# A change to a kernel

A Trainium2 kernel in raw Bass. Each change is traced through the code before it is run; then its result is given, and at the end why.

## The inputs

From the reference program:

~~~python
kernel_name = 'mk_adaln_ffn_d2_seqx_r8_5ba528'
~~~

The reference program's inputs, by name, type and shape:

~~~text
x: float32 [32, 128, 128]
cond_1024: float32 [32, 128]
L0_cond_Wz: float32 [256, 128]
L0_cond_bz: float32 [128]
L0_cond_Wr: float32 [256, 128]
L0_cond_br: float32 [128]
L0_cond_Wh: float32 [256, 128]
L0_cond_bh: float32 [128]
L0_cond_Wp: float32 [128, 128]
L0_cond_bp: float32 [128]
L0_ffn_Ws1: float32 [128, 512]
L0_ffn_bs1: float32 [512]
L0_ffn_Ws2: float32 [256, 128]
L0_ffn_bs2: float32 [128]
L0_ffn_We1: float32 [12, 128, 768]
L0_ffn_be1: float32 [12, 768]
L0_ffn_We2: float32 [12, 384, 128]
L0_ffn_be2: float32 [12, 128]
L0_ffn_Wr: float32 [128, 12]
L0_ffn_br: float32 [12]
L1_cond_Wx: float32 [128, 128]
L1_cond_Wh: float32 [128, 128]
L1_cond_b: float32 [128]
L1_ffn_ln1_w: float32 [128]
L1_ffn_ln1_b: float32 [128]
L1_ffn_w1: float32 [512, 128]
L1_ffn_b1: float32 [512]
L1_ffn_ln2_w: float32 [512]
L1_ffn_ln2_b: float32 [512]
L1_ffn_w2: float32 [128, 512]
L1_ffn_b2: float32 [128]
~~~

## The kernel

This version passes the check below. Parts that the changes do not touch are left out, as marked.

~~~python
from contextlib import ExitStack
import concourse.bass as bass
from concourse import mybir
F32 = mybir.dt.float32
BF16 = mybir.dt.bfloat16
F16 = mybir.dt.float16
I32 = mybir.dt.int32
U32 = mybir.dt.uint32
ALU = mybir.AluOpType
ACT = mybir.ActivationFunctionType
AX_X = mybir.AxisListType.X
P = 128
BATCH, STEPS, D = 32, 128, 128
TOKENS = BATCH * STEPS
QUAD = 4
QUADS = STEPS // QUAD
PAIRS = QUADS // 2
E = 12
HS, HR = 2 * D, 3 * D
TAU = 1.5
HID = 512
EPS = 1e-5
MAGIC = 12582912.0
N_SLOT_TILES = 2 * TOKENS // P + E
N_SLOT_TILES += -N_SLOT_TILES % 4
N_SLOTS = N_SLOT_TILES * P
B1_AT, B2_AT = 0, E * 2 * HR
BS1_AT = B2_AT + E * D
BS2_AT = BS1_AT + 2 * HS
BR_AT = BS2_AT + D
BG_AT = BR_AT + P
N_BIAS = BG_AT + 3 * P
BIAS_ROWS = N_BIAS // P
W_SCALE = 64.0
ds = bass.ds
def valid(q, lo=0, hi=QUADS):
    return lo <= q < hi if isinstance(q, int) else True
def build(nc, x_t, x_tok, h0_t, gru_w, gru_wp, gru_bp, we1, we2, ws1, ws2, wr, bias,
          rnn_wx, rnn_wh, rnn_b, w1_t, w2_t, ln1_w, ln1_b, b1, ln2_w, ln2_b, b2, out):
    with ExitStack() as ctx:
        def sb(name, shape, dt=F32):
            return ctx.enter_context(nc.sbuf_tensor(name, shape, dt))
        def sem(name):
            return ctx.enter_context(nc.semaphore(name))
        bank = [ctx.enter_context(nc.psum_tensor(f"bank{i}", [P, 512], F32)) for i in range(8)]
        slots_in = nc.dram_tensor("slots_in", (N_SLOTS, D), F32, kind="Internal").ap()
        slots_out = nc.dram_tensor("slots_out", (N_SLOTS, D), F32, kind="Internal").ap()
        ident = sb("ident", [P, P])
        ident_b = sb("ident_b", [P, P], BF16)
        ones_b = sb("ones_b", [P, P], BF16)
        ones_f = sb("ones_f", [P, P])
        before = sb("before", [P, P], BF16)
        iota_e = sb("iota_e", [P, E])
        iota_t = sb("iota_t", [1, N_SLOT_TILES])
        zeros = sb("zeros", [P, D])
# ... lines 56 to 106 left out
        tix = [sb(f"tix{p}", [P, 8], U32) for p in range(2)]
        top_v = sb("top_v", [P, QUADS, 2])
        top_i = sb("top_i", [P, QUADS, 2])
        s_gl = sb("s_gl", [P, HS])
        s_act = sb("s_act", [P, HS])
        s_at = sb("s_at", [P, HS])
        hot = sb("hot", [P, 2, QUADS, E], BF16)
        hot_any = sb("hot_any", [P, QUADS, E], BF16)
        cnt = sb("cnt", [P, 4, E])
        ones_e = sb("ones_e", [P, E])
        ends = sb("ends", [P, E])
        base = sb("base", [P, E])
        where_e = sb("where_e", [P, QUADS, E])
        picked = sb("picked", [P, 2, QUADS, E])
        slot_f = sb("slot_f", [P, 2, QUADS])
        slot = sb("slot", [P, 2, QUADS], U32)
        past = sb("past", [1, N_SLOT_TILES, E])
        eid_f = sb("eid_f", [1, N_SLOT_TILES])
        eid_m = sb("eid_m", [1, N_SLOT_TILES])
        eid = sb("eid", [1, N_SLOT_TILES], I32)
        v_gap = sb("v_gap", [P, QUADS])
        th = sb("th", [P, QUADS])
        pick_w = sb("pick_w", [P, 2, QUADS])
        xg = [sb(f"xg{p}", [P, D]) for p in range(2)]
        xg_t = [sb(f"xg_t{p}", [P, P]) for p in range(2)]
        e_gl = [sb(f"e_gl{p}", [P, HR]) for p in range(2)]
        e_act = [sb(f"e_act{p}", [P, HR]) for p in range(2)]
# ... lines 134 to 172 left out
        l1_in = sem("l1_in")
        bias_loaded = sem("bias_loaded")
        bias_moved = sem("bias_moved")
        consts = sem("consts")
        consts_c = sem("consts_c")
        zeroed = sem("zeroed")
        w_scaled = sem("w_scaled")
        bias_chain = sem("bias_chain")
        bias_split = sem("bias_split")
        h0_in = sem("h0_in")
        w_split = sem("w_split")
        hp_ready = sem("hp_ready")
        r_gate = sem("r_gate")
# ... lines 186 to 197 left out
        h_tok_ready = sem("h_tok_ready")
        lg_done = sem("lg_done")
        lg_read = sem("lg_read")
        rt = sem("rt")
        sh_done = sem("sh_done")
        s_gelu = sem("s_gelu")
        s_act_ready = sem("s_act_ready")
        sT_done = sem("sT_done")
        s_at_ready = sem("s_at_ready")
        sy_done = sem("sy_done")
        res_ready = sem("res_ready")
        sl = sem("sl")
        th_ready = sem("th_ready")
        rank_done = sem("rank_done")
        eid_ready = sem("eid_ready")
        slot_ready = sem("slot_ready")
        pw_ready = sem("pw_ready")
        scattered = sem("scattered")
        xg_in = [sem(f"xg_in{p}") for p in range(2)]
        xgT_done = sem("xgT_done")
# ... lines 218 to 254 left out
        o_out = [sem(f"o_out{p}") for p in range(2)]
        wq = sem("wq")
        wsum_ready = sem("wsum_ready")
        wsum_done = sem("wsum_done")
        wq_ready = sem("wq_ready")
        ROUTER_STEPS = 3
        r_ps, zc_ps = bank[0:2], bank[2:4]
        t_ps, a_ps, y_ps, l_ps = bank[4], bank[5], bank[6], bank[7]
        ea_ps, eg_ps = bank[0:2], bank[2:4]
        ex_ps, et_ps, ey_ps = bank[4], bank[5], bank[6:8]
        rank_ps = bank[7]
        rx_ps = bank[0:2]
        in_ps, rt_ps, m1_ps, m2_ps, q2t_ps = bank[2], bank[3], bank[4:6], bank[6], bank[7]
        x1t_at, q1t_at = 0, 2 * P
        def z_cols(s):
            return slice(s * BATCH, (s + 1) * BATCH)
        def c_cols(s):
            return slice(P + s * BATCH, P + (s + 1) * BATCH)
# ... lines 273 to 275 left out
        def _(sp):
            first = 4 * P
            sp.dma_start(g_w[:, :, :, :], gru_w.rearrange("k (i g n) -> k i g n", i=2, g=3)).then_inc(gru_in, 16)
            sp.dma_start(xt_sb[:, 0:first], x_t[:, 0:first]).then_inc(gru_in, 16)
            sp.dma_start(bias_in[:, :], bias).then_inc(bias_loaded, 16)
            sp.dma_start(wp_sb[:, :], gru_wp).then_inc(gru_in, 16)
            sp.dma_start(bp_sb[:, :], gru_bp).then_inc(gru_in, 16)
            sp.dma_start(h_prev[:, :], h0_t).then_inc(h0_in, 16)
            sp.dma_start(r_start[:, :], h0_t).then_inc(h0_in, 16)
            sp.dma_start(ws1_sb[:, :], ws1).then_inc(ffn_in, 16)
            sp.dma_start(ws2_sb[:, :, :], ws2.rearrange("k (c n) -> k c n", c=2)).then_inc(ffn_in, 16)
            sp.dma_start(wr_sb[:, :], wr).then_inc(ffn_in, 16)
            sp.dma_start(xt_sb[:, first:TOKENS], x_t[:, first:TOKENS]).then_inc(gru_x, 16)
            sp.dma_start(res[:, :, :], x_tok.rearrange("q (i n) -> q i n", i=QUADS)).then_inc(ffn_in, 16)
            sp.wait_ge(bias_split, 3)
            for part in range(3):
                sp.dma_start(bias3[part:part + 1, :].rearrange("a (r n) -> a r n", n=P),
                             bias_p[:, part, :]).then_inc(bias_moved, 16)
            sp.dma_start(we1_sb[:, :], we1).then_inc(exp_in, 16)
            sp.dma_start(we2_sb[:, :], we2).then_inc(exp_in, 16)
            for dst, src in ((wx_sb, rnn_wx), (rwh_sb, rnn_wh), (rb_sb, rnn_b), (w1_raw, w1_t), (w2_raw, w2_t)):
                sp.dma_start(dst[:, :], src).then_inc(l1_in, 16)
            for dst, src in ((ln1w_sb, ln1_w), (ln1b_sb, ln1_b), (b1_sb, b1), (ln2w_sb, ln2_w),
                             (ln2b_sb, ln2_b), (b2_sb, b2)):
                sp.dma_start(dst[:, :], src.to_broadcast([P, src.shape[1]])).then_inc(l1_in, 16)
            sp.wait_ge(consts, 7)
            for i in range(4):
                n = N_SLOTS // 4
                sp.dma_start(slots_in[i * n:(i + 1) * n, :].rearrange("(i p) d -> p i d", p=P),
                             zeros[:, :].unsqueeze(1).to_broadcast([P, n // P, D])).then_inc(zeroed, 16)
            sp.wait_ge(scattered, 16 * 2 * QUADS)
            for p in range(2):
                sp.dma_start(xg[p][:, :], slots_in[ds(p * P, P), :]).then_inc(xg_in[p], 16)
            def expert_io(k, p):
                i = 2 * k + p
                if valid(i + 2, 0, N_SLOT_TILES):
                    sp.wait_ge(xgT_done, i + 1)
                    sp.dma_start(xg[p][:, :], slots_in[ds((i + 2) * P, P), :]).then_inc(xg_in[p], 16)
                if valid(i - 2, 0, N_SLOT_TILES):
                    sp.wait_ge(e_y_ready, i - 1)
                    sp.dma_start(slots_out[ds((i - 2) * P, P), :], e_y[p][:, :]).then_inc(e_y_out[p], 16)
            expert_io(0, 0)
            expert_io(0, 1)
            with sp.Fori(1, N_SLOT_TILES // 2 - 1) as k:
                expert_io(k, 0)
                expert_io(k, 1)
            for i in range(N_SLOT_TILES - 2, N_SLOT_TILES + 2):
                expert_io(i // 2, i % 2)
            def store(k, p):
                i = 2 * k + p
                sp.wait_ge(o_ready, i + 1)
                sp.dma_start(out[ds(i * P, P), :], o_sb[p][:, :]).then_inc(o_out[p], 16)
            with sp.Fori(0, QUADS // 2) as k:
                store(k, 0)
                store(k, 1)
            for p in range(2):
                sp.wait_ge(o_out[p], 16 * (QUADS // 2))
        @block.gpsimd
        def _(pool):
            pool.memset(ident[:, :], 0.0).then_inc(consts_c, 1)
            pool.memset(ident_b[:, :], 0.0).then_inc(consts_c, 1)
            pool.memset(before[:, :], 0.0).then_inc(consts_c, 1)
            pool.memset(ones_f[:, :], 1.0).then_inc(consts, 1)
            pool.memset(ones_b[:, :], 1.0).then_inc(consts, 1)
            pool.memset(zeros[:, :], 0.0).then_inc(consts, 1)
            pool.memset(ones_e[:, :], 1.0).then_inc(consts, 1)
            pool.wait_ge(consts_c, 3)
            for m in (ident, ident_b):
                pool.affine_select(out=m[:, :], in_=m[:, :], compare_op=ALU.not_equal, fill=1.0, base=0,
                                   pattern=[[-1, P]], channel_multiplier=1).then_inc(consts, 1)
            pool.affine_select(out=before[:, :], in_=before[:, :], compare_op=ALU.is_ge, fill=1.0, base=0,
                               pattern=[[-1, P]], channel_multiplier=1).then_inc(consts, 1)
            pool.memset(scale_row[:, :], W_SCALE).then_inc(consts, 1)
            pool.wait_ge(gru_in, 16 * 4)
            pool.tensor_scalar(gx[:, :, :], g_w[:, 0, :, :], W_SCALE, None, ALU.mult).then_inc(w_scaled, 1)
            pool.iota(iota_e[:, :], [[1, E]], base=0, channel_multiplier=0,
                      allow_small_or_imprecise_dtypes=True).then_inc(consts, 1)
            pool.iota(iota_t[:, :], [[1, N_SLOT_TILES]], base=0, channel_multiplier=0,
                      allow_small_or_imprecise_dtypes=True).then_inc(consts, 1)
            pool.wait_ge(ffn_in, 16 * 4)
            pool.tensor_scalar(ws1_sb[:, :], ws1_sb[:, :], 0.5, None, ALU.mult).then_inc(w_scaled, 1)
            pool.tensor_scalar(wr_sb[:, :], wr_sb[:, :], 0.5, None, ALU.mult).then_inc(w_scaled, 1)
            pool.wait_ge(zeroed, 64)
            pool.wait_ge(slot_ready, 1)
            pool.wait_ge(h_tok_ready, QUADS)
            for j in range(QUADS):
                for k in range(2):
                    pool.indirect_dma_start(
                        out=slots_in, out_offset=bass.IndirectOffsetOnAxis(ap=slot[:, k, j:j + 1], axis=0),
                        in_=h_tok[:, j, :], in_offset=None).then_inc(scattered, 16)
            for p in range(2):
                pool.wait_ge(e_y_out[p], 16 * (N_SLOT_TILES // 2))
            def collect(m, k):
                if (m, k) != (0, 0):
                    pool.wait_ge(gathered, 64 * m + 32 * k)
                for p in range(2):
                    pool.indirect_dma_start(
                        out=y_got[:, k, 2 * m + p, :], out_offset=None, in_=slots_out,
                        in_offset=bass.IndirectOffsetOnAxis(ap=slot[:, k, 2 * m + p:2 * m + p + 1], axis=0))\
                        .then_inc(gathered, 16)
# ... lines 376 to 379 left out
            for m in range(-1, PAIRS + 2):
                if m + 3 < PAIRS:
                    collect(m + 3, 0)
                if m + 1 < PAIRS:
                    pool.wait_ge(x1_ready, 2 * (m + 2))
                    pool.tensor_tensor(res[:, 2 * (m + 1):2 * (m + 2), :], x1[:, :, :],
                                       b2_sb[:, :].unsqueeze(1).to_broadcast([P, 2, D]), ALU.add).then_inc(x1_kept, 1)
                if 0 <= m - 2 < PAIRS:
                    for p in range(2):
# ... lines 389 to 392 left out
                if 0 <= m - 1 < PAIRS:
                    pool.wait_ge(qm1_ready, m)
                    if m >= 2:
                        pool.wait_ge(q1T_done, m - 1)
                    pool.tensor_scalar(q1[:, :, :], qm1[:, :, :], -MAGIC, 1.0, ALU.add, ALU.mult).then_inc(q1_ready, 1)
        @block.tensor
        def _(pe):
            pe.wait_ge(consts, 10)
            pe.wait_ge(gru_in, 16 * 4)
            pe.wait_ge(w_scaled, 3)
            pe.wait_ge(w_split, 7)
            pe.wait_ge(bias_moved, 48)
            def steps_of(ps, lo):
                return ps[:, lo:lo + P].rearrange("q (s b) -> q s b", s=QUAD)
# ... lines 407 to 412 left out
            def add(dst, w, v):
                return pe.matmul(dst, w, v, start=False, stop=False, skip_group_check=True)
            def add_high(dst, w, g, v):
                add(dst, w[:, 0, g, :], v[:, 0, :])
                add(dst, w[:, 1, g, :], v[:, 0, :])
            def shared_up(p, half):
                pe.matmul(a_ps[:, half * HS:(half + 1) * HS], h2[p][:, :, :], ws1_sb[:, half * HS:(half + 1) * HS],
                          start=(half == 0), stop=False, skip_group_check=True)
            def logits(p):
                pe.matmul(l_ps[:, 0:E], h2[p][:, :, :], wr_sb[:, :], start=True, stop=False)
                pe.matmul(l_ps[:, 0:E], ones_b[0:3, :], bias3[:, BR_AT:BR_AT + E], start=False,
                          stop=True).then_inc(lg_done, 1)
            def shared_bias():
                add(a_ps[:, 0:2 * HS], ones_b[0:3, :], bias3[:, BS1_AT:BS1_AT + 2 * HS]).then_inc(sh_done, 1)
            def gru_quad(k, p, last=False):
                q = 2 * k + p
                side = valid(q - 1)
# ... lines 430 to 489 left out
                    shared_down(q - 1)
            def shared_turn(j):
                pe.wait_ge(s_act_ready, j + 1)
                pe.wait_ge(h_tok_ready, j + 1)
                pe.transpose(t_ps[:, 0:P], s_act[:, 0:P], ident[:, :])
                pe.transpose(t_ps[:, P:2 * P], s_act[:, P:2 * P], ident[:, :]).then_inc(sT_done, 1)
            def shared_down(j):
                pe.wait_ge(s_at_ready, j + 1)
                if valid(j, 1):
                    pe.wait_ge(res_ready, j)
                pe.matmul(y_ps[:, 0:D], s_at[:, 0:P], ws2_sb[:, 0, :], start=True, stop=False)
                pe.matmul(y_ps[:, 0:D], s_at[:, P:2 * P], ws2_sb[:, 1, :], start=False, stop=False)
                pe.matmul(y_ps[:, 0:D], ones_b[0:3, :], bias3[:, BS2_AT:BS2_AT + D], start=False,
                          stop=True).then_inc(sy_done, 1)
            for g in range(3):
                x_part(0, 0, g)
# ... lines 506 to 516 left out
            pe.wait_ge(lg_read, QUADS - 1)
            logits(o)
            pe.wait_ge(s_act_ready, QUADS - 1)
            shared_up(o, 0)
            shared_up(o, 1)
            shared_bias()
            shared_turn(QUADS - 1)
            shared_down(QUADS - 1)
            pe.wait_ge(sl, 3)
            pe.matmul(rank_ps[:, 0:QUADS * E], before[:, :], hot_any[:, :, :], start=True, stop=False,
                      skip_group_check=True)
            for j in range(QUADS):
                n = QUADS - j
                mm = pe.matmul(rank_ps[:, (j + 1) * E:(QUADS + 1) * E].rearrange("q (n e) -> q n e", e=E), ones_b[:, :],
                               hot_any[:, j:j + 1, :].to_broadcast([P, n, E]), start=False, stop=(j == QUADS - 1),
                               skip_group_check=True)
            mm.then_inc(rank_done, 1)
            pe.wait_ge(wsum_ready, 2)
            pe.matmul(y_ps[:, 256:258], ones_f[:, :], w_abs[:, :], start=True, stop=True).then_inc(wsum_done, 1)
            pe.wait_ge(exp_in, 32)
            pe.wait_ge(eid_ready, 1)
            e_regs = [[pe.alloc_register(f"expert{n}_{p}") for p in range(2)] for n in range(2)]
            def load_experts(n, i):
                pe.load(e_regs[n], eid[0:1, ds(i, 2)])
            def expert_of(n, p):
                return pe.snap(e_regs[n][p], min_val=0, max_val=E - 1)
            def turn_in(i, p):
                pe.wait_ge(xg_in[p], 16 * (i // 2 + 1) if isinstance(i, int) else 8 * (i - p) + 16)
                pe.transpose(ex_ps[:, 0:P], xg[p][:, :], ident[:, :]).then_inc(xgT_done, 1)
            def expert(i, p, n):
                if valid(i - 2, 0, N_SLOT_TILES):
                    pe.wait_ge(e_act_ready, i - 1)
                    for c in range(3):
# ... lines 550 to 552 left out
                        if c == 1 and valid(i, 0, N_SLOT_TILES):
                            pe.wait_ge(xg_t_ready, i + 1)
                    mm.then_inc(eT_done, 1)
                elif valid(i, 0, N_SLOT_TILES):
                    pe.wait_ge(xg_t_ready, i + 1)
                if valid(i, 0, N_SLOT_TILES):
                    e = expert_of(n, p)
                    for half, ps in enumerate((eg_ps, ea_ps)):
# ... lines 561 to 563 left out
                        mm = pe.matmul(ps[p][:, 0:HR], ones_b[0:3, :], bias3[:, ds(e * (2 * HR) + (B1_AT + at), HR)],
                                       start=False, stop=True)
                        mm.then_inc(up_done, 1)
                if valid(i + 1, 0, N_SLOT_TILES):
                    turn_in(i + 1, 1 - p)
# ... lines 569 to 600 left out
            def rnn_x(p):
                pe.matmul(rx_ps[p][:, 0:P], wx_sb[:, :], x1_t[:, p, :], start=True, stop=False, skip_group_check=True)
            def turn_r(p):
                pe.transpose(rt_ps[:, p * P:(p + 1) * P], r_t[p][:, :, :], ident[:, :]).then_inc(rT_done, 1)
# ... lines 605 to 610 left out
            def up(i):
                pe.matmul(m1_ps[i][:, :], q1_t[:, i, :], w1_q[:, :], start=True, stop=True).then_inc(m1_done, 1)
# ... lines 613 to 677 left out
        def _(act):
            act.wait_ge(gru_in, 16 * 4)
            def gru_quad(k, p, last=False):
                q = 2 * k + p
                side = valid(q - 1)
                for s in range(QUAD):
                    act.wait_ge(r_gate, 4 * q + s + 1)
                    act.activation(g_r[:, :], r_ps[p][:, z_cols(s)], ACT.Tanh, scale=0.5 / W_SCALE).then_inc(r_tanhed, 1)
                    act.wait_ge(z_gate, 4 * q + s + 1)
                    act.activation(g_z[:, :], zc_ps[p][:, z_cols(s)], ACT.Tanh, scale=0.5 / W_SCALE).then_inc(z_tanhed, 1)
                    act.wait_ge(c_done, 4 * q + s + 1)
                    act.activation(g_c[:, :], zc_ps[p][:, c_cols(s)], ACT.Tanh, scale=1.0 / W_SCALE).then_inc(c_tanh, 1)
                    if s == 0 and side:
                        keep_h(q - 1)
                    if s == 1 and side:
                        shared_gelu(q - 1)
                    if s == 3 and side:
                        shared_copy(q - 1)
                if not last:
                    act.wait_ge(prop_done, q + 1)
                    act.activation(h_prev[:, :], zc_ps[p][:, prop_cols], ACT.Tanh, scale=1.0 / W_SCALE,
                                   bias=bp_sb[:, :]).then_inc(prop_tanh, 1)
            def keep_h(j):
                act.wait_ge(hT_done, j + 1)
                act.activation(h_tok[:, ds(j, 1), :].rearrange("q a n -> q (a n)"), t_ps[:, 0:P], ACT.Copy,
                               scale=0.5).then_inc(h_tok_ready, 1)
            def shared_gelu(j):
                act.wait_ge(sh_done, j + 1)
                act.activation(s_gl[:, :], a_ps[:, HS:2 * HS], ACT.Gelu).then_inc(s_gelu, 1)
            def shared_copy(j):
                act.wait_ge(sT_done, j + 1)
                act.activation(s_at[:, :], t_ps[:, 0:HS], ACT.Copy).then_inc(s_at_ready, 1)
# ... lines 710 to 713 left out
                gru_quad(k, 1)
            gru_quad(QUADS // 2 - 1, 0)
            gru_quad(QUADS // 2 - 1, 1, last=True)
            keep_h(QUADS - 1)
            shared_gelu(QUADS - 1)
            shared_copy(QUADS - 1)
            act.wait_ge(sl, 4)
            act.activation(th[:, :], v_gap[:, :], ACT.Tanh, scale=0.5).then_inc(th_ready, 1)
            def copy_in(i, p):
                act.wait_ge(xgT_done, i + 1)
                act.activation(xg_t[p][:, :], ex_ps[:, 0:P], ACT.Copy).then_inc(xg_t_ready, 1)
            def expert(k, p):
                i = 2 * k + p
# ... lines 727 to 747 left out
            def copy_x1(m):
                act.wait_ge(x1T_done, m + 1)
                act.activation(x1_t[:, :, :], in_ps[:, x1t_at:x1t_at + 2 * P].rearrange("q (a n) -> q a n", a=2),
                               ACT.Copy).then_inc(x1_t_ready, 1)
            def copy_q2(m, p):
                act.wait_ge(q2T_done, 2 * m + 2)
                act.activation(q2_t[:, p, :], q2t_ps[:, p * HID // 2:(p + 1) * HID // 2].bitcast(BF16),
                               ACT.Copy).then_inc(q2_t_ready, 1)
            def round2(m, p):
                act.wait_ge(to_int_ready, m + 3)
                act.activation(ln2[:, p, :], ln2[:, p, :], ACT.Copy, bias=MAGIC,
                               scale=to_int[:, 2 + p:3 + p]).then_inc(qm2_ready, 1)
# ... lines 760 to 813 left out
        def _(dve):
# ... lines 815 to 839 left out
            def gru_quad(k, p):
                q = 2 * k + p
                side = valid(q - 1)
                for s in range(QUAD):
                    t = 4 * q + s
                    n = 3 * t
                    if s == 0:
                        dve.wait_ge(prop_tanh, q)
                        dve.wait_ge(h_ready, t)
                        dve.tensor_scalar(h_prev_p[:, 0, :], h_prev[:, :], 2.0, None, ALU.mult).then_inc(hp_ready, 1)
                        dve.tensor_scalar(h_prev2[:, :], h_prev[:, :], 2.0, None, ALU.mult).then_inc(hp_ready, 1)
                        dve.wait_ge(hp_ready, 3 * q + 2)
                        dve.tensor_tensor(h_prev_p[:, 1, :], h_prev2[:, :], h_prev_p[:, 0, :], ALU.subtract)\
                           .then_inc(hp_ready, 1)
                    prev = h_prev2[:, :] if s == 0 else h2[p][:, s - 1, :]
                    dve.wait_ge(r_tanhed, t + 1)
                    if s > 0:
                        dve.wait_ge(h_ready, t)
                    dve.scalar_tensor_tensor(g_rh_p[:, 0, :], g_r[:, :], 1.0, prev, ALU.add, ALU.mult).then_inc(rh_ready, 1)
                    dve.scalar_tensor_tensor(g_rh[:, :], g_r[:, :], 1.0, prev, ALU.add, ALU.mult).then_inc(rh_ready, 1)
                    dve.wait_ge(rh_ready, n + 2)
                    dve.tensor_tensor(g_rh_p[:, 1, :], g_rh[:, :], g_rh_p[:, 0, :], ALU.subtract).then_inc(rh_ready, 1)
                    dve.wait_ge(z_tanhed, t + 1)
                    dve.scalar_tensor_tensor(g_na_p[:, 0, :], g_z[:, :], 1.0, prev, ALU.subtract, ALU.mult)\
                       .then_inc(na_ready, 1)
                    dve.scalar_tensor_tensor(g_na[:, :], g_z[:, :], 1.0, prev, ALU.subtract, ALU.mult).then_inc(na_ready, 1)
                    dve.wait_ge(na_ready, n + 2)
                    dve.tensor_tensor(g_na_p[:, 1, :], g_na[:, :], g_na_p[:, 0, :], ALU.subtract).then_inc(na_ready, 1)
                    if s == 1 and side:
                        router(q - 1, 1 - p, 0)
                    dve.wait_ge(c_tanh, t + 1)
                    dve.scalar_tensor_tensor(g_e_p[:, 0, :], g_z[:, :], 1.0, g_c[:, :], ALU.add, ALU.mult).then_inc(e_ready, 1)
                    dve.scalar_tensor_tensor(g_e[:, :], g_z[:, :], 1.0, g_c[:, :], ALU.add, ALU.mult).then_inc(e_ready, 1)
                    dve.wait_ge(e_ready, n + 2)
                    dve.tensor_tensor(g_e_p[:, 1, :], g_e[:, :], g_e_p[:, 0, :], ALU.subtract).then_inc(e_ready, 1)
                    if s == 0 and valid(q - 2):
                        dve.wait_ge(sh_done, q - 1)
                        dve.wait_ge(lg_done, q - 1)
                        dve.wait_ge(hT_done, q - 1)
                    dve.scalar_tensor_tensor(h2[p][:, s, :], g_na[:, :], -0.5, g_e[:, :],
                                             ALU.mult, ALU.add).then_inc(h_ready, 1)
                    if s == 1 and side:
                        router(q - 1, 1 - p, 1)
                    if s == 2 and side:
                        shared_act(q - 1)
                    if s == 0 and valid(q - 2):
                        add_shared(q - 2)
            def router(j, p, part):
                n = ROUTER_STEPS * j
                if part == 0:
                    dve.wait_ge(lg_done, j + 1)
                    dve.tensor_scalar(lg[p][:, :], l_ps[:, 0:E], 1.0 / TAU, None, ALU.mult).then_inc(lg_read, 1)
                    dve.wait_ge(lg_read, j + 1)
                    dve.tensor_copy(touched[:, 0:1], lg[p][:, 0:1])
                    dve.max(top[p][:, :], lg[p][:, :]).then_inc(rt, 1)
                else:
                    dve.wait_ge(rt, n + 1)
                    dve.tensor_copy(top_v[:, ds(j, 1), :].rearrange("q a n -> q (a n)"), top[p][:, 0:2])
                    dve.max_index(tix[p][:, :], top[p][:, :], lg[p][:, :]).then_inc(rt, 1)
                    dve.wait_ge(rt, n + 2)
                    dve.tensor_copy(top_i[:, ds(j, 1), :].rearrange("q a n -> q (a n)"), tix[p][:, 0:2]).then_inc(rt, 1)
            def shared_act(j):
                dve.wait_ge(s_gelu, j + 1)
                if valid(j, 1):
                    dve.wait_ge(sT_done, j)
                dve.tensor_tensor(s_act[:, :], a_ps[:, 0:HS], s_gl[:, :], ALU.mult).then_inc(s_act_ready, 1)
            def add_shared(j):
                dve.wait_ge(sy_done, j + 1)
                r = res[:, ds(j, 1), :].rearrange("q a n -> q (a n)")
                dve.tensor_tensor(r, r, y_ps[:, 0:D], ALU.add).then_inc(res_ready, 1)
            dve.wait_ge(ffn_in, 16 * 4)
            dve.wait_ge(h0_in, 32)
            gru_quad(0, 0)
            gru_quad(0, 1)
            with dve.Fori(1, QUADS // 2) as k:
                gru_quad(k, 0)
                gru_quad(k, 1)
            add_shared(QUADS - 2)
            router(QUADS - 1, 1, 0)
            router(QUADS - 1, 1, 1)
            shared_act(QUADS - 1)
            add_shared(QUADS - 1)
            dve.wait_ge(consts, 10)
            dve.wait_ge(rt, ROUTER_STEPS * QUADS)
            for k in range(2):
                dve.tensor_tensor(hot[:, k, :, :], iota_e[:, :].unsqueeze(1).to_broadcast([P, QUADS, E]),
                                  top_i[:, :, k:k + 1].to_broadcast([P, QUADS, E]), ALU.is_equal).then_inc(sl, 1)
            dve.wait_ge(sl, 2)
            dve.tensor_tensor(hot_any[:, :, :], hot[:, 0, :, :], hot[:, 1, :, :], ALU.add).then_inc(sl, 1)
            dve.tensor_tensor(v_gap[:, :], top_v[:, :, 0], top_v[:, :, 1], ALU.subtract).then_inc(sl, 1)
            dve.wait_ge(rank_done, 1)
            dve.tensor_scalar(cnt[:, 0, :], rank_ps[:, QUADS * E:(QUADS + 1) * E], 1.0 / P, 0.5 - 0.5 / P,
                              ALU.mult, ALU.add).then_inc(sl, 1)
            dve.wait_ge(sl, 5)
            dve.tensor_scalar(cnt[:, 1, :], cnt[:, 0, :], MAGIC, None, ALU.add).then_inc(sl, 1)
            dve.wait_ge(sl, 6)
            dve.tensor_scalar(cnt[:, 2, :], cnt[:, 1, :], MAGIC, None, ALU.subtract).then_inc(sl, 1)
            dve.wait_ge(sl, 7)
            dve.tensor_tensor_scan(ends[:, :], ones_e[:, :], cnt[:, 2, :], 0.0, ALU.mult, ALU.add).then_inc(sl, 1)
            dve.wait_ge(sl, 8)
            dve.tensor_tensor(cnt[:, 3, :], ends[:, :], cnt[:, 2, :], ALU.subtract).then_inc(sl, 1)
            dve.wait_ge(sl, 9)
            dve.tensor_scalar(base[:, :], cnt[:, 3, :], float(P), None, ALU.mult).then_inc(sl, 1)
            dve.wait_ge(sl, 10)
            dve.tensor_tensor(where_e[:, :, :], rank_ps[:, 0:QUADS * E].rearrange("q (j e) -> q j e", e=E),
                              base[:, :].unsqueeze(1).to_broadcast([P, QUADS, E]), ALU.add).then_inc(sl, 1)
            dve.wait_ge(sl, 11)
            for k in range(2):
                dve.tensor_tensor(picked[:, k, :, :], hot[:, k, :, :], where_e[:, :, :], ALU.mult).then_inc(sl, 1)
            dve.wait_ge(sl, 13)
            dve.tensor_reduce(slot_f[:, :, :], picked[:, :, :, :], AX_X, ALU.add).then_inc(sl, 1)
            dve.wait_ge(sl, 14)
            dve.tensor_copy(slot[:, :, :], slot_f[:, :, :]).then_inc(slot_ready, 1)
            dve.tensor_tensor(past[:, :, :], ends[0:1, :].unsqueeze(1).to_broadcast([1, N_SLOT_TILES, E]),
                              iota_t[:, :].unsqueeze(2).to_broadcast([1, N_SLOT_TILES, E]), ALU.is_le).then_inc(sl, 1)
            dve.wait_ge(sl, 15)
            dve.tensor_reduce(eid_f[:, :], past[:, :, :], AX_X, ALU.add).then_inc(sl, 1)
            dve.wait_ge(sl, 16)
            dve.tensor_scalar(eid_m[:, :], eid_f[:, :], float(E - 1), None, ALU.min).then_inc(sl, 1)
            dve.wait_ge(sl, 17)
            dve.tensor_copy(eid[:, :], eid_m[:, :]).then_inc(eid_ready, 1)
            dve.wait_ge(th_ready, 1)
            dve.tensor_scalar(pick_w[:, 0, :], th[:, :], 0.5, 0.5, ALU.mult, ALU.add).then_inc(pw_ready, 1)
            dve.tensor_scalar(pick_w[:, 1, :], th[:, :], -0.5, 0.5, ALU.mult, ALU.add).then_inc(pw_ready, 1)
            dve.wait_ge(l1_in, 16 * 11)
            for n, w in enumerate((w1_raw, w2_raw)):
                dve.tensor_reduce(w_abs[:, n:n + 1], w[:, :], AX_X, ALU.add, apply_absolute_value=True)\
                   .then_inc(wsum_ready, 1)
            dve.wait_ge(wsum_done, 1)
            dve.tensor_scalar(w_mean[:, :], y_ps[:, 256:258], 1.0 / (D * HID), EPS, ALU.mult, ALU.max).then_inc(wq, 1)
            dve.wait_ge(wq, 1)
            dve.reciprocal(w_inv[:, :], w_mean[:, :]).then_inc(wq, 1)
# ... lines 972 to 974 left out
            for n, (w, wq_out) in enumerate(((w1_raw, w1_q), (w2_raw, w2_q))):
                dve.wait_ge(wq, 4 + 2 * n)
                dve.tensor_scalar(wq_tmp[:, 0, :], w[:, :], w_inv[:, n:n + 1], MAGIC, ALU.mult, ALU.add).then_inc(wq, 1)
                dve.wait_ge(wq, 5 + 2 * n)
                dve.tensor_scalar(wq_tmp[:, 1, :], wq_tmp[:, 0, :], MAGIC + 1.0, MAGIC - 1.0, ALU.min, ALU.max)\
                   .then_inc(wq, 1)
                dve.wait_ge(wq, 6 + 2 * n)
                dve.tensor_scalar(wq_out[:, :], wq_tmp[:, 1, :], MAGIC, None, ALU.subtract).then_inc(wq_ready, 1)
            def expert(k, p):
                i = 2 * k + p
# ... lines 985 to 1005 left out
            def row(j):
                return res[:, ds(j, 1), :].rearrange("q a n -> q (a n)")
# ... lines 1008 to 1010 left out
                def sig(ins):
                    ins.then_inc(dv, 1)
                    done[0] += 1
                    return done[0]
                def after(n):
                    dve.wait_ge(dv, at + n)
# ... lines 1017 to 1159 left out
def kernel(**inputs):
# ... lines 1161 to 1169 left out
    def split_rows(w, parts):
        return w.reshape(parts, P, w.shape[-1]).transpose(1, 0, 2).reshape(P, -1)
# ... lines 1172 to 1200 left out
    for name, a in laid.items():
        a = np.ascontiguousarray(a)
        arrays[f"in_{name}"] = a
        args.append(nc.dram_tensor(f"in_{name}", a.shape, _mybir.dt.from_np(a.dtype), kind="ExternalInput").ap())
    args.append(nc.dram_tensor("out_0", (TOKENS, D), F32, kind="ExternalOutput").ap())
# ... lines 1206 to 1210 left out
~~~

## The check

Each version is built for the chip and then run in the instruction-level simulator with its race detector on. The run must end, and the outputs must be finite and agree with the reference within bounds. A version can fail by a data race, a semaphore race, a deadlock, NaN or inf, wrong values, a read of memory that it has not written, or a refusal by the build. The simulator fills memory that was never written with NaN and refuses most reads of bytes that still belong to an earlier tile.

## Change 1, to the kernel above

~~~diff
--- before.py
+++ after.py
@@ -23,7 +23,8 @@
 MAGIC = 12582912.0
 N_SLOT_TILES = 2 * TOKENS // P + E
 N_SLOT_TILES += -N_SLOT_TILES % 4
-N_SLOTS = N_SLOT_TILES * P
+REGION = TOKENS + P
+N_ROWS = E * REGION + P
 B1_AT, B2_AT = 0, E * 2 * HR
 BS1_AT = B2_AT + E * D
 BS2_AT = BS1_AT + 2 * HS
@@ -43,8 +44,8 @@
         def sem(name):
             return ctx.enter_context(nc.semaphore(name))
         bank = [ctx.enter_context(nc.psum_tensor(f"bank{i}", [P, 512], F32)) for i in range(8)]
-        slots_in = nc.dram_tensor("slots_in", (N_SLOTS, D), F32, kind="Internal").ap()
-        slots_out = nc.dram_tensor("slots_out", (N_SLOTS, D), F32, kind="Internal").ap()
+        slots_in = nc.dram_tensor("slots_in", (N_ROWS, D), F32, kind="Internal").ap()
+        slots_out = nc.dram_tensor("slots_out", (N_SLOT_TILES * P, D), F32, kind="Internal").ap()
         ident = sb("ident", [P, P])
         ident_b = sb("ident_b", [P, P], BF16)
         ones_b = sb("ones_b", [P, P], BF16)
@@ -110,20 +111,38 @@
         s_gl = sb("s_gl", [P, HS])
         s_act = sb("s_act", [P, HS])
         s_at = sb("s_at", [P, HS])
+        region_at = sb("region_at", [P, E])
+        acc = sb("acc", [P, E], BF16)
+        hot_q = sb("hot_q", [P, 2, E])
+        any_q = sb("any_q", [P, E], BF16)
+        where_q = sb("where_q", [P, E])
+        pick12 = sb("pick12", [P, 2, E])
+        pick6 = sb("pick6", [P, 2, E // 2])
+        pick3 = sb("pick3", [P, 2, E // 4])
+        pick1 = sb("pick1", [P, 2, 1])
+        sent_f = sb("sent_f", [P, 2, QUADS])
+        sent = sb("sent", [P, 2, QUADS], U32)
         hot = sb("hot", [P, 2, QUADS, E], BF16)
-        hot_any = sb("hot_any", [P, QUADS, E], BF16)
         cnt = sb("cnt", [P, 4, E])
         ones_e = sb("ones_e", [P, E])
         ends = sb("ends", [P, E])
-        base = sb("base", [P, E])
-        where_e = sb("where_e", [P, QUADS, E])
+        tail_f = sb("tail_f", [1, E])
+        tail = sb("tail", [1, E], I32)
+        spare = sb("spare", [1, E])
+        shift = sb("shift", [P, E])
         picked = sb("picked", [P, 2, QUADS, E])
+        shift_f = sb("shift_f", [P, 2, QUADS])
         slot_f = sb("slot_f", [P, 2, QUADS])
         slot = sb("slot", [P, 2, QUADS], U32)
         past = sb("past", [1, N_SLOT_TILES, E])
+        past_spare = sb("past_spare", [1, N_SLOT_TILES, E])
         eid_f = sb("eid_f", [1, N_SLOT_TILES])
         eid_m = sb("eid_m", [1, N_SLOT_TILES])
         eid = sb("eid", [1, N_SLOT_TILES], I32)
+        start_s = sb("start_s", [1, N_SLOT_TILES])
+        start_f = sb("start_f", [1, N_SLOT_TILES])
+        start_m = sb("start_m", [1, N_SLOT_TILES])
+        start_row = sb("start_row", [1, N_SLOT_TILES], I32)
         v_gap = sb("v_gap", [P, QUADS])
         th = sb("th", [P, QUADS])
         pick_w = sb("pick_w", [P, 2, QUADS])
@@ -176,6 +195,13 @@
         consts = sem("consts")
         consts_c = sem("consts_c")
         zeroed = sem("zeroed")
+        hot_ready = sem("hot_ready")
+        any_ready = sem("any_ready")
+        acc_ready = sem("acc_ready")
+        rank_ready = sem("rank_ready")
+        picks = sem("picks")
+        tail_ready = sem("tail_ready")
+        start_ready = sem("start_ready")
         w_scaled = sem("w_scaled")
         bias_chain = sem("bias_chain")
         bias_split = sem("bias_split")
@@ -207,7 +233,9 @@
         sy_done = sem("sy_done")
         res_ready = sem("res_ready")
         sl = sem("sl")
+        gap_ready = sem("gap_ready")
         th_ready = sem("th_ready")
+        count_done = sem("count_done")
         rank_done = sem("rank_done")
         eid_ready = sem("eid_ready")
         slot_ready = sem("slot_ready")
@@ -258,11 +286,12 @@
         wsum_done = sem("wsum_done")
         wq_ready = sem("wq_ready")
         ROUTER_STEPS = 3
+        PICK_STEPS = 6
         r_ps, zc_ps = bank[0:2], bank[2:4]
         t_ps, a_ps, y_ps, l_ps = bank[4], bank[5], bank[6], bank[7]
         ea_ps, eg_ps = bank[0:2], bank[2:4]
         ex_ps, et_ps, ey_ps = bank[4], bank[5], bank[6:8]
-        rank_ps = bank[7]
+        rank_at, count_at = D, 2 * E
         rx_ps = bank[0:2]
         in_ps, rt_ps, m1_ps, m2_ps, q2t_ps = bank[2], bank[3], bank[4:6], bank[6], bank[7]
         x1t_at, q1t_at = 0, 2 * P
@@ -299,18 +328,26 @@
                              (ln2b_sb, ln2_b), (b2_sb, b2)):
                 sp.dma_start(dst[:, :], src.to_broadcast([P, src.shape[1]])).then_inc(l1_in, 16)
             sp.wait_ge(consts, 7)
-            for i in range(4):
-                n = N_SLOTS // 4
-                sp.dma_start(slots_in[i * n:(i + 1) * n, :].rearrange("(i p) d -> p i d", p=P),
-                             zeros[:, :].unsqueeze(1).to_broadcast([P, n // P, D])).then_inc(zeroed, 16)
+            sp.dma_start(slots_in[E * REGION:N_ROWS, :], zeros[:, :]).then_inc(zeroed, 16)
+            tails = [sp.alloc_register(f"tail{e}") for e in range(E)]
+            sp.wait_ge(tail_ready, 1)
+            sp.load(tails, tail[0:1, 0:E])
+            for e in range(E):
+                row = sp.snap(tails[e], min_val=e * REGION, max_val=e * REGION + TOKENS)
+                sp.dma_start(slots_in[ds(row, P), :], zeros[:, :]).then_inc(zeroed, 16)
+            def load_slots(i, p):
+                row = sp.value_load(start_row[0:1, ds(i, 1)], min_val=0, max_val=E * REGION)
+                sp.dma_start(xg[p][:, :], slots_in[ds(row, P), :]).then_inc(xg_in[p], 16)
+            sp.wait_ge(start_ready, 1)
             sp.wait_ge(scattered, 16 * 2 * QUADS)
+            sp.wait_ge(zeroed, 16 * (E + 1))
             for p in range(2):
-                sp.dma_start(xg[p][:, :], slots_in[ds(p * P, P), :]).then_inc(xg_in[p], 16)
+                load_slots(p, p)
             def expert_io(k, p):
                 i = 2 * k + p
                 if valid(i + 2, 0, N_SLOT_TILES):
                     sp.wait_ge(xgT_done, i + 1)
-                    sp.dma_start(xg[p][:, :], slots_in[ds((i + 2) * P, P), :]).then_inc(xg_in[p], 16)
+                    load_slots(i + 2, p)
                 if valid(i - 2, 0, N_SLOT_TILES):
                     sp.wait_ge(e_y_ready, i - 1)
                     sp.dma_start(slots_out[ds((i - 2) * P, P), :], e_y[p][:, :]).then_inc(e_y_out[p], 16)
@@ -352,17 +389,43 @@
                       allow_small_or_imprecise_dtypes=True).then_inc(consts, 1)
             pool.iota(iota_t[:, :], [[1, N_SLOT_TILES]], base=0, channel_multiplier=0,
                       allow_small_or_imprecise_dtypes=True).then_inc(consts, 1)
+            pool.iota(region_at[:, :], [[REGION, E]], base=0, channel_multiplier=0,
+                      allow_small_or_imprecise_dtypes=True).then_inc(consts, 1)
+            pool.memset(acc[:, :], 0.0).then_inc(acc_ready, 1)
             pool.wait_ge(ffn_in, 16 * 4)
             pool.tensor_scalar(ws1_sb[:, :], ws1_sb[:, :], 0.5, None, ALU.mult).then_inc(w_scaled, 1)
             pool.tensor_scalar(wr_sb[:, :], wr_sb[:, :], 0.5, None, ALU.mult).then_inc(w_scaled, 1)
-            pool.wait_ge(zeroed, 64)
-            pool.wait_ge(slot_ready, 1)
-            pool.wait_ge(h_tok_ready, QUADS)
             for j in range(QUADS):
+                n = PICK_STEPS * j
+                pool.wait_ge(rt, ROUTER_STEPS * j + 2)
+                for k in range(2):
+                    pool.tensor_scalar(hot_q[:, k, :], iota_e[:, :], tix[j % 2][:, k:k + 1], None,
+                                       ALU.is_equal).then_inc(hot_ready, 1)
+                pool.wait_ge(hot_ready, 2 * j + 2)
+                pool.tensor_tensor(any_q[:, :], hot_q[:, 0, :], hot_q[:, 1, :], ALU.add).then_inc(any_ready, 1)
+                pool.wait_ge(rank_ready, j + 1)
+                pool.tensor_tensor(pick12[:, :, :], hot_q[:, :, :],
+                                   where_q[:, :].unsqueeze(1).to_broadcast([P, 2, E]), ALU.mult).then_inc(picks, 1)
+                if j < QUADS - 1:
+                    pool.tensor_tensor(acc[:, :], acc[:, :], any_q[:, :], ALU.add).then_inc(acc_ready, 1)
+                pool.wait_ge(picks, n + 1)
+                pool.tensor_tensor(pick6[:, :, :], pick12[:, :, 0:6], pick12[:, :, 6:12], ALU.add).then_inc(picks, 1)
+                pool.wait_ge(picks, n + 2)
+                pool.tensor_tensor(pick3[:, :, :], pick6[:, :, 0:3], pick6[:, :, 3:6], ALU.add).then_inc(picks, 1)
+                pool.wait_ge(picks, n + 3)
+                pool.tensor_tensor(pick1[:, :, :], pick3[:, :, 0:1], pick3[:, :, 1:2], ALU.add).then_inc(picks, 1)
+                pool.wait_ge(picks, n + 4)
+                pool.tensor_tensor(sent_f[:, :, j:j + 1], pick1[:, :, :], pick3[:, :, 2:3], ALU.add).then_inc(picks, 1)
+                pool.wait_ge(picks, n + 5)
+                pool.tensor_scalar(sent[:, :, j:j + 1], sent_f[:, :, j:j + 1], 1.0, 0.0, ALU.mult,
+                                   ALU.add).then_inc(picks, 1)
+                pool.wait_ge(picks, n + 6)
+                pool.wait_ge(h_tok_ready, j + 1)
                 for k in range(2):
                     pool.indirect_dma_start(
-                        out=slots_in, out_offset=bass.IndirectOffsetOnAxis(ap=slot[:, k, j:j + 1], axis=0),
+                        out=slots_in, out_offset=bass.IndirectOffsetOnAxis(ap=sent[:, k, j:j + 1], axis=0),
                         in_=h_tok[:, j, :], in_offset=None).then_inc(scattered, 16)
+            pool.wait_ge(slot_ready, 1)
             for p in range(2):
                 pool.wait_ge(e_y_out[p], 16 * (N_SLOT_TILES // 2))
             def collect(m, k):
@@ -397,7 +460,7 @@
                     pool.tensor_scalar(q1[:, :, :], qm1[:, :, :], -MAGIC, 1.0, ALU.add, ALU.mult).then_inc(q1_ready, 1)
         @block.tensor
         def _(pe):
-            pe.wait_ge(consts, 10)
+            pe.wait_ge(consts, 11)
             pe.wait_ge(gru_in, 16 * 4)
             pe.wait_ge(w_scaled, 3)
             pe.wait_ge(w_split, 7)
@@ -493,10 +556,19 @@
                 pe.wait_ge(h_tok_ready, j + 1)
                 pe.transpose(t_ps[:, 0:P], s_act[:, 0:P], ident[:, :])
                 pe.transpose(t_ps[:, P:2 * P], s_act[:, P:2 * P], ident[:, :]).then_inc(sT_done, 1)
+            def ranks(j):
+                pe.wait_ge(any_ready, j + 1)
+                at = y_ps[:, rank_at:rank_at + E]
+                pe.matmul(at, before[:, :], any_q[:, :], start=True, stop=False, skip_group_check=True)
+                return pe.matmul(at, ones_b[:, :], acc[:, :], start=False, stop=True, skip_group_check=True)
             def shared_down(j):
                 pe.wait_ge(s_at_ready, j + 1)
-                if valid(j, 1):
-                    pe.wait_ge(res_ready, j)
+                if isinstance(j, int) and j == QUADS - 1:
+                    pe.wait_ge(rank_ready, QUADS)
+                else:
+                    if valid(j, 1):
+                        pe.wait_ge(rank_ready, j)
+                    ranks(j)
                 pe.matmul(y_ps[:, 0:D], s_at[:, 0:P], ws2_sb[:, 0, :], start=True, stop=False)
                 pe.matmul(y_ps[:, 0:D], s_at[:, P:2 * P], ws2_sb[:, 1, :], start=False, stop=False)
                 pe.matmul(y_ps[:, 0:D], ones_b[0:3, :], bias3[:, BS2_AT:BS2_AT + D], start=False,
@@ -520,17 +592,13 @@
             shared_up(o, 0)
             shared_up(o, 1)
             shared_bias()
+            pe.wait_ge(rank_ready, QUADS - 1)
+            ranks(QUADS - 1).then_inc(rank_done, 1)
+            pe.matmul(l_ps[:, count_at:count_at + E], ones_b[:, :], any_q[:, :], start=True, stop=False)
+            pe.matmul(l_ps[:, count_at:count_at + E], ones_b[:, :], acc[:, :], start=False,
+                      stop=True).then_inc(count_done, 1)
             shared_turn(QUADS - 1)
             shared_down(QUADS - 1)
-            pe.wait_ge(sl, 3)
-            pe.matmul(rank_ps[:, 0:QUADS * E], before[:, :], hot_any[:, :, :], start=True, stop=False,
-                      skip_group_check=True)
-            for j in range(QUADS):
-                n = QUADS - j
-                mm = pe.matmul(rank_ps[:, (j + 1) * E:(QUADS + 1) * E].rearrange("q (n e) -> q n e", e=E), ones_b[:, :],
-                               hot_any[:, j:j + 1, :].to_broadcast([P, n, E]), start=False, stop=(j == QUADS - 1),
-                               skip_group_check=True)
-            mm.then_inc(rank_done, 1)
             pe.wait_ge(wsum_ready, 2)
             pe.matmul(y_ps[:, 256:258], ones_f[:, :], w_abs[:, :], start=True, stop=True).then_inc(wsum_done, 1)
             pe.wait_ge(exp_in, 32)
@@ -717,7 +785,7 @@
             keep_h(QUADS - 1)
             shared_gelu(QUADS - 1)
             shared_copy(QUADS - 1)
-            act.wait_ge(sl, 4)
+            act.wait_ge(gap_ready, 1)
             act.activation(th[:, :], v_gap[:, :], ACT.Tanh, scale=0.5).then_inc(th_ready, 1)
             def copy_in(i, p):
                 act.wait_ge(xgT_done, i + 1)
@@ -884,6 +952,7 @@
                         shared_act(q - 1)
                     if s == 0 and valid(q - 2):
                         add_shared(q - 2)
+                        place()
             def router(j, p, part):
                 n = ROUTER_STEPS * j
                 if part == 0:
@@ -907,57 +976,78 @@
                 dve.wait_ge(sy_done, j + 1)
                 r = res[:, ds(j, 1), :].rearrange("q a n -> q (a n)")
                 dve.tensor_tensor(r, r, y_ps[:, 0:D], ALU.add).then_inc(res_ready, 1)
+            def place():
+                dve.tensor_tensor(where_q[:, :], y_ps[:, rank_at:rank_at + E], region_at[:, :],
+                                  ALU.add).then_inc(rank_ready, 1)
             dve.wait_ge(ffn_in, 16 * 4)
             dve.wait_ge(h0_in, 32)
+            dve.wait_ge(consts, 11)
             gru_quad(0, 0)
             gru_quad(0, 1)
             with dve.Fori(1, QUADS // 2) as k:
                 gru_quad(k, 0)
                 gru_quad(k, 1)
             add_shared(QUADS - 2)
+            place()
             router(QUADS - 1, 1, 0)
             router(QUADS - 1, 1, 1)
+            dve.wait_ge(rank_done, 1)
+            place()
+            dve.wait_ge(count_done, 1)
+            count = l_ps[:, count_at:count_at + E]
+            dve.tensor_tensor(tail_f[:, :], l_ps[0:1, count_at:count_at + E], region_at[0:1, :], ALU.add).then_inc(sl, 1)
+            dve.tensor_scalar(cnt[:, 0, :], count, 1.0 / P, 0.5 - 0.5 / P, ALU.mult, ALU.add).then_inc(sl, 1)
+            dve.wait_ge(sl, 1)
+            dve.tensor_copy(tail[:, :], tail_f[:, :]).then_inc(tail_ready, 1)
+            dve.wait_ge(sl, 2)
+            dve.tensor_scalar(cnt[:, 1, :], cnt[:, 0, :], MAGIC, None, ALU.add).then_inc(sl, 1)
+            dve.wait_ge(sl, 3)
+            dve.tensor_scalar(cnt[:, 2, :], cnt[:, 1, :], MAGIC, None, ALU.subtract).then_inc(sl, 1)
+            dve.wait_ge(sl, 4)
+            dve.tensor_tensor_scan(ends[:, :], ones_e[:, :], cnt[:, 2, :], 0.0, ALU.mult, ALU.add).then_inc(sl, 1)
+            dve.tensor_scalar(spare[:, :], cnt[0:1, 2, :], -float(P), float(REGION), ALU.mult, ALU.add).then_inc(sl, 1)
+            dve.wait_ge(sl, 6)
+            dve.tensor_tensor(past[:, :, :], ends[0:1, :].unsqueeze(1).to_broadcast([1, N_SLOT_TILES, E]),
+                              iota_t[:, :].unsqueeze(2).to_broadcast([1, N_SLOT_TILES, E]), ALU.is_le).then_inc(sl, 1)
+            dve.wait_ge(sl, 7)
+            dve.tensor_tensor(past_spare[:, :, :], past[:, :, :],
+                              spare[:, :].unsqueeze(1).to_broadcast([1, N_SLOT_TILES, E]), ALU.mult).then_inc(sl, 1)
+            dve.wait_ge(sl, 8)
+            dve.tensor_reduce(start_s[:, :], past_spare[:, :, :], AX_X, ALU.add).then_inc(sl, 1)
+            dve.wait_ge(sl, 9)
+            dve.scalar_tensor_tensor(start_f[:, :], iota_t[:, :], float(P), start_s[:, :], ALU.mult, ALU.add)\
+               .then_inc(sl, 1)
+            dve.wait_ge(sl, 10)
+            dve.tensor_scalar(start_m[:, :], start_f[:, :], float(E * REGION), None, ALU.min).then_inc(sl, 1)
+            dve.wait_ge(sl, 11)
+            dve.tensor_copy(start_row[:, :], start_m[:, :]).then_inc(start_ready, 1)
+            dve.tensor_reduce(eid_f[:, :], past[:, :, :], AX_X, ALU.add).then_inc(sl, 1)
+            dve.wait_ge(sl, 12)
+            dve.tensor_scalar(eid_m[:, :], eid_f[:, :], float(E - 1), None, ALU.min).then_inc(sl, 1)
+            dve.wait_ge(sl, 13)
+            dve.tensor_copy(eid[:, :], eid_m[:, :]).then_inc(eid_ready, 1)
             shared_act(QUADS - 1)
             add_shared(QUADS - 1)
-            dve.wait_ge(consts, 10)
+            dve.tensor_tensor(cnt[:, 3, :], ends[:, :], cnt[:, 2, :], ALU.subtract).then_inc(sl, 1)
+            dve.wait_ge(sl, 14)
+            dve.scalar_tensor_tensor(shift[:, :], cnt[:, 3, :], float(P), region_at[:, :], ALU.mult,
+                                     ALU.subtract).then_inc(sl, 1)
             dve.wait_ge(rt, ROUTER_STEPS * QUADS)
             for k in range(2):
                 dve.tensor_tensor(hot[:, k, :, :], iota_e[:, :].unsqueeze(1).to_broadcast([P, QUADS, E]),
                                   top_i[:, :, k:k + 1].to_broadcast([P, QUADS, E]), ALU.is_equal).then_inc(sl, 1)
-            dve.wait_ge(sl, 2)
-            dve.tensor_tensor(hot_any[:, :, :], hot[:, 0, :, :], hot[:, 1, :, :], ALU.add).then_inc(sl, 1)
-            dve.tensor_tensor(v_gap[:, :], top_v[:, :, 0], top_v[:, :, 1], ALU.subtract).then_inc(sl, 1)
-            dve.wait_ge(rank_done, 1)
-            dve.tensor_scalar(cnt[:, 0, :], rank_ps[:, QUADS * E:(QUADS + 1) * E], 1.0 / P, 0.5 - 0.5 / P,
-                              ALU.mult, ALU.add).then_inc(sl, 1)
-            dve.wait_ge(sl, 5)
-            dve.tensor_scalar(cnt[:, 1, :], cnt[:, 0, :], MAGIC, None, ALU.add).then_inc(sl, 1)
-            dve.wait_ge(sl, 6)
-            dve.tensor_scalar(cnt[:, 2, :], cnt[:, 1, :], MAGIC, None, ALU.subtract).then_inc(sl, 1)
-            dve.wait_ge(sl, 7)
-            dve.tensor_tensor_scan(ends[:, :], ones_e[:, :], cnt[:, 2, :], 0.0, ALU.mult, ALU.add).then_inc(sl, 1)
-            dve.wait_ge(sl, 8)
-            dve.tensor_tensor(cnt[:, 3, :], ends[:, :], cnt[:, 2, :], ALU.subtract).then_inc(sl, 1)
-            dve.wait_ge(sl, 9)
-            dve.tensor_scalar(base[:, :], cnt[:, 3, :], float(P), None, ALU.mult).then_inc(sl, 1)
-            dve.wait_ge(sl, 10)
-            dve.tensor_tensor(where_e[:, :, :], rank_ps[:, 0:QUADS * E].rearrange("q (j e) -> q j e", e=E),
-                              base[:, :].unsqueeze(1).to_broadcast([P, QUADS, E]), ALU.add).then_inc(sl, 1)
-            dve.wait_ge(sl, 11)
+            dve.wait_ge(sl, 17)
             for k in range(2):
-                dve.tensor_tensor(picked[:, k, :, :], hot[:, k, :, :], where_e[:, :, :], ALU.mult).then_inc(sl, 1)
-            dve.wait_ge(sl, 13)
-            dve.tensor_reduce(slot_f[:, :, :], picked[:, :, :, :], AX_X, ALU.add).then_inc(sl, 1)
-            dve.wait_ge(sl, 14)
+                dve.tensor_tensor(picked[:, k, :, :], hot[:, k, :, :],
+                                  shift[:, :].unsqueeze(1).to_broadcast([P, QUADS, E]), ALU.mult).then_inc(sl, 1)
+            dve.tensor_tensor(v_gap[:, :], top_v[:, :, 0], top_v[:, :, 1], ALU.subtract).then_inc(gap_ready, 1)
+            dve.wait_ge(sl, 19)
+            dve.tensor_reduce(shift_f[:, :, :], picked[:, :, :, :], AX_X, ALU.add).then_inc(sl, 1)
+            dve.wait_ge(sl, 20)
+            dve.wait_ge(picks, PICK_STEPS * QUADS)
+            dve.tensor_tensor(slot_f[:, :, :], shift_f[:, :, :], sent_f[:, :, :], ALU.add).then_inc(sl, 1)
+            dve.wait_ge(sl, 21)
             dve.tensor_copy(slot[:, :, :], slot_f[:, :, :]).then_inc(slot_ready, 1)
-            dve.tensor_tensor(past[:, :, :], ends[0:1, :].unsqueeze(1).to_broadcast([1, N_SLOT_TILES, E]),
-                              iota_t[:, :].unsqueeze(2).to_broadcast([1, N_SLOT_TILES, E]), ALU.is_le).then_inc(sl, 1)
-            dve.wait_ge(sl, 15)
-            dve.tensor_reduce(eid_f[:, :], past[:, :, :], AX_X, ALU.add).then_inc(sl, 1)
-            dve.wait_ge(sl, 16)
-            dve.tensor_scalar(eid_m[:, :], eid_f[:, :], float(E - 1), None, ALU.min).then_inc(sl, 1)
-            dve.wait_ge(sl, 17)
-            dve.tensor_copy(eid[:, :], eid_m[:, :]).then_inc(eid_ready, 1)
             dve.wait_ge(th_ready, 1)
             dve.tensor_scalar(pick_w[:, 0, :], th[:, :], 0.5, 0.5, ALU.mult, ALU.add).then_inc(pw_ready, 1)
             dve.tensor_scalar(pick_w[:, 1, :], th[:, :], -0.5, 0.5, ALU.mult, ALU.add).then_inc(pw_ready, 1)
~~~

### Trace

1. The diff in order.
- Constants: `REGION` = 4096+128 = 4224, `N_ROWS` = 12·4224+128 = 50816; `N_SLOT_TILES` stays 76.
- `slots_in` grows to `N_ROWS` rows; `slots_out` keeps 76·128.
- SBUF: adds `region_at`, `acc`, `hot_q`, `any_q`, `where_q`, the `pick*` tiles, `sent*`, `tail*`, `spare`, `shift*`, `past_spare`, `start_*`; drops `hot_any`, `base`, `where_e`.
- Semaphores: adds `hot_ready`, `any_ready`, `acc_ready`, `rank_ready`, `picks`, `tail_ready`, `start_ready`, `gap_ready`, `count_done`.
- PSUM: ranks go to `y_ps[:, 128:140]` (bank 6), counts to `l_ps[:, 24:36]` (bank 7).
- SP: zeroes only a spare block and 12 tails; loads expert tiles by `start_row`.
- Pool: one more iota, memset of `acc`, per-quad selection and scatter.
- PE: `ranks`, a changed wait in `shared_down`, count matmuls; the old rank block goes.
- ACT: waits `gap_ready`.
- DVE: `place()`, an earlier consts wait, the final chain reordered.

2. `consts`. Four memsets, three selects, `scale_row` and three iotas give 11, so PE and DVE waits of 11 can be met. Pool reaches the iotas after its own `consts_c` and `gru_in` 64 (four loads); neither needs DVE. SP's wait of 7 still covers `zeros`, the third increment.

3. Are Pool's first reads ordered? `hot_q` reads `iota_e` after `rt` 2, which DVE posts only after `consts` 11. `tix[0]` is written by `max_index`, the second `rt` increment of a quad, so 3j+2 is the right count. PE's first read of `acc` follows `w_scaled` 3, whose second and third increments come from Pool instructions behind the memset. Each Q7 core runs its shares in order, and completion needs all eight, so that increment covers the memset. All of Pool's tensor work is per partition, hence on one core's own lanes.

4. Pool at j=0: `hot_ready` 2, `any_q`, `any_ready` 1, wait `rank_ready` 1, `pick12` (`picks` 1), `acc` add, then `picks` 2, 3, 4, 5, 6. At j=15, n=90 and waits run 91..96; at j=31, n=186 and waits run to 192. Widths are 12, 6, 3, then column 0+1, then +2: all twelve experts are summed. The `tensor_scalar` takes a uint32 `[P, 1]` scalar. The Trainium skill states own-dtype pointer scalars for Vector and does not say for Pool; the indices are small and compare exactly if converted. That remains an uncertainty, not a finding.

5. Is a Pool buffer overwritten early? `any_q(j+1)` is written after `rank_ready` j+1, that is after `place` j, which follows `sy_done` j+1, behind `ranks(j)` in PE order. Matmuls complete in order, so PE has read both `any_q` and `acc`. The `acc` add comes after the same wait. PE's `ranks(j+1)` sees that add because `any_ready` j+2 is a later Pool completion. At j=31 the add is skipped and the count matmuls read `any_q` plus `acc` through quad 30: the full total. `acc` is at most 31 per partition, exact in bf16.

6. `where_q`: `place` j+1 needs `any_ready` j+2, which Pool posts after `picks` 6(j+1), so `pick12` j is done. `tix[j%2]` is rewritten by `router(j+2)` in DVE's quad j+3; `place` j in quad j+2 already closes the Pool read through `any_ready`, PE and `sy_done`.

7. Could the loop deadlock? In quad q, DVE does `place` for q-2 at s=0 and posts router q-1 at s=1. Pool then makes `any_ready` q, and PE's `shared_down(q-1)` needs that plus `rank_ready` q-1. It already needed `s_at_ready`, a product of DVE s=2, so nothing in this wait points forward. Pool's previous iteration also needs `h_tok_ready`, given by ACT in an earlier quad. Part of `gru_quad` on PE is left out. `place` runs for 0..29 at q=2..31, then 30, then 31: 32 times.

8. Bank 6. `shared_down(j)` no longer waits `res_ready`, but `rank_ready` j comes from a DVE instruction behind `add_shared(j-1)`; both reads are finished. `ranks` starts, accumulates and stops before the down group starts. That start clears bits over the bank, not data, so columns 128:140 survive for `place`. `ranks(31)` waits 31; `shared_down(31)` waits 32, after `place` 31. The later write to `y_ps[:, 256:258]` waits `wsum_ready` 2, issued behind `add_shared(31)`.

9. Bank 7. The count matmuls follow `ranks(31)`, which waits `any_ready` 32, after `rt` 95 and hence after the last read of logits. DVE reads the counts after `count_done`; the experts' reuse of the bank follows `eid_ready`, later in DVE order. PE issues the counts before `shared_turn(31)`, so DVE placing `shared_act(31)` after the count chain forms no cycle.

10. `sl` by hand: `tail_f` 1, `cnt` 2, 3, 4, `ends` 5, `spare` 6, `past` 7, `past_spare` 8, `start_s` 9, `start_f` 10, `start_m` 11, `eid_f` 12, `eid_m` 13, `cnt3` 14, `shift` 15, `hot` 16 and 17, `picked` 18 and 19, `shift_f` 20, `slot_f` 21. Each consumer waits at its producer's number. The PE and ACT waits on `sl` are gone, leaving one engine on it.

11. Addresses. For tile i of expert e, 128·i plus the sum over earlier experts of 4224−128·tiles equals 4224e+128·(i−first). Past all experts the sum is at least 50688 and is clamped there, the spare zero block; 50688+128 = 50816 is in bounds. `slot` = sent + 128·first − 4224e is the matching `slots_out` row. All integers stay far below 2^24.

12. Is every row read written? The scatters fill `count` rows, the tail DMA the next 128, reaching past the round-up to 128. With count 4096 the tail ends exactly at the region's end. Tail rows and scattered rows are disjoint at their actual addresses, so the missing Pool wait on `zeroed` exposes no overlap. Before loading, SP waits `scattered` 1024 (64 DMAs) and `zeroed` 208 (13), both full totals. Whether a detector widens an indirect write to the whole tensor is unknown; the 64 scatters already write that tensor with no wait between them.

13. SP registers: `tail` is loaded after `tail_ready`, `start_row` after `start_ready`. Twelve registers plus snaps and six `value_load` sites are new pressure; the Trainium skill does not say the limit. The SP weight and bias loads precede the new waits, so they cannot be starved by them.

14. Final path: `slot_f` waits `picks` 192; Pool reaches that after `rank_ready` 32, posted before. Pool waits `slot_ready` only after its scatters, and DVE needs nothing from those. `v_gap` is followed by `gap_ready`, and ACT's tanh follows it: no cycle.

15. Weighing: no fault follows from the printed lines. The riskiest new access is PE reading the single-buffered `any_q`/`acc` while Pool moves on, closed by `pool.wait_ge(rank_ready, j + 1)`. Left over are the uint32 scalar on Pool, the registers, and the treatment of tail zeroing beside scatters. The forecast is a pass.

Verdict before the run: it passes the check (chance of passing: 79 in 100).

### Result

The version passed the check.

## Why change 1 passed

A near version failed with a data race:

~~~text
RaceCondition: Single-core race (core 0)
WRITE(acc) without proper synchronization with prior op READ(acc) which is PE instruction #2519, but this WRITE is only synchronized with PE instructions through #2517.
Prior Instruction I-2374 :  PE Matmult out=[dt.float32@bank7_set+24:[[512, 128], [1, 12]]] in=[dt.bfloat16@acc_set:[[12, 128], [1, 12]], dt.bfloat16@ones_b_set:[[128, 128], [1, 128]]] start_tensor_calc=False stop_tensor_calc=True tile_size=(128, 128) tile_position=(0, 0)  update:S[count_done]++1
[cut]
~~~

From that version to this one:

~~~diff
--- before.py
+++ after.py
@@ -407,5 +407,6 @@
                 pool.tensor_tensor(pick12[:, :, :], hot_q[:, :, :],
                                    where_q[:, :].unsqueeze(1).to_broadcast([P, 2, E]), ALU.mult).then_inc(picks, 1)
-                pool.tensor_tensor(acc[:, :], acc[:, :], any_q[:, :], ALU.add).then_inc(acc_ready, 1)
+                if j < QUADS - 1:
+                    pool.tensor_tensor(acc[:, :], acc[:, :], any_q[:, :], ALU.add).then_inc(acc_ready, 1)
                 pool.wait_ge(picks, n + 1)
                 pool.tensor_tensor(pick6[:, :, :], pick12[:, :, 0:6], pick12[:, :, 6:12], ALU.add).then_inc(picks, 1)
~~~

The easiest place to break is the single-buffered `acc`, which Pool updates in place while PE reads it. For each quad through 30, `pool.wait_ge(rank_ready, j + 1)` orders the update: `place()` for quad j posts that count only after the PE matmuls of `ranks(j)` have finished, through `sy_done` in the loop.

Quad 31 differs. PE reads `acc` twice there: in `ranks(QUADS - 1)`, covered by `rank_done` and then `rank_ready` 32, and again in the count matmul that increments `count_done`. DVE posts `rank_ready` 32 before it waits on `count_done`, so Pool's wait says nothing about that second read. The near version still ran the `acc` add at j=31. Its message names exactly this pair: WRITE(acc) against the PE Matmult with `update:S[count_done]++1`, the write being synchronized with PE only through #2517 while the read is #2519. Two matmuls lie past the covered point: the one on `any_q` and the one on `acc`.

The guard `if j < QUADS - 1:` removes the add that no wait covers. Its sum would also have counted quad 31 twice had it landed before the read, since the count already adds `any_q`. The rule comes from the code and the message: a semaphore covers only instructions up to the one that increments it.

On a chip. No chip run of this version is shown, and a pass in the simulator leaves that open.

The trace in hindsight. The forecast was right. Step 5 decided it: "At j=31 the add is skipped and the count matmuls read `any_q` plus `acc` through quad 30". It gives this as arithmetic and does not say that `rank_ready` 32 leaves the count matmul uncovered, so the closing line named in step 15, `pool.wait_ge(rank_ready, j + 1)`, closes quads 0 to 30 only.

Step 10 counts the `sl` increments correctly, and its "PE and ACT waits on `sl` are gone" holds. Its "Each consumer waits at its producer's number" is loose: `past` waits `sl` 6 where `ends` is 5, and the instruction that writes `cnt[:, 3, :]` has no wait directly before it. Earlier DVE waits already cover its inputs, so every producer is still covered.

The result settles the uint32 scalar and the tail zeroing for the simulator only. Step 7 leaned on left-out `gru_quad` lines.

To carry over. When a change adds a second reader of a buffer after the instruction whose semaphore releases the writer, check the last trip: either the next write must be ordered after the new read, by this release or by another wait, or no write may follow it.
